# A change to a kernel

A Trainium2 kernel in raw Bass. Each change is traced through the code before it is run; then its result is given, and at the end why.

## The inputs

From the reference program:

~~~python
kernel_name = 'mk_gnn_resnorm_d1_gnn_r8_7ff9af'
~~~

The reference program's inputs, by name, type and shape:

~~~text
x: float32 [1250, 768]
src: int32 [40000]
dst: int32 [40000]
edge_type_3: int32 [40000]
L0_gnn_W1: float32 [3, 768, 768]
L0_gnn_q1: float32 [768, 4]
L0_gnn_k1: float32 [768, 4]
L0_gnn_b1: float32 [768]
L0_gnn_W2: float32 [3, 768, 768]
L0_gnn_q2: float32 [768, 1]
L0_gnn_k2: float32 [768, 1]
L0_gnn_b2: float32 [768]
~~~

## The kernel

This version passes the check below. Parts that the changes do not touch are left out, as marked.

~~~python
from contextlib import ExitStack
import concourse.bass as bass
from concourse import mybir
P = 128
F32 = mybir.dt.float32
F32R = mybir.dt.float32r
BF16 = mybir.dt.bfloat16
I32 = mybir.dt.int32
U32 = mybir.dt.uint32
U16 = mybir.dt.uint16
ALU = mybir.AluOpType
ACT = mybir.ActivationFunctionType
AX = mybir.AxisListType.X
SLOPE = 0.2
Z_EPS = 1e-16
LN_EPS = 1e-5
BIG = 1e30
CODE_DST = 8192
CODE_TYPE = 2048
WIN = 8
RUN = 3
GRAN = 32
def rgat(nc, x, src, dst, etype, W1, q1, k1, b1, W2, q2, k2, b2, out):
    N, F = x.shape
    E = src.shape[0]
    R = W1.shape[0]
    H = q1.shape[1]
    HD = F // H
    KT = F // P
    NT = (N + P - 1) // P
    NP = NT * P
    TAIL = N - (NT - 1) * P
    RS = R * NT
    HP = H // 2
    QC = 2 * R * H
    QC2 = 2 * R
    HF = F // 2
    EP = 125
    EC = E // EP
    NW = NP // WIN
    SW = NW // 2
    WM = RS * WIN
    RUNL = RUN * P
    NROW = E // GRAN
    PADL = RUNL
    XB = 2 * (HD + 1)
    DH = NP // 2
    DT = NT // 2
    XW = F + 2
    assert EP * EC == E and R == 3 and H == 4 and WM * 2 <= 512 and NW <= 2 * P and HD * 2 == HF
    code_d = nc.dram_tensor("code_d", [E + PADL], F32).ap()
    runs_d = nc.dram_tensor("runs_d", [NROW, RUNL], F32).ap()
    xr_d = nc.dram_tensor("xr_d", [RS, 2, P, XB], F32).ap()
    xr2_d = nc.dram_tensor("xr2_d", [RS, P, XW], F32).ap()
    ab_d = nc.dram_tensor("ab_d", [QC, NP], F32).ap()
    ab2_d = nc.dram_tensor("ab2_d", [QC2, NP], F32).ap()
    with ExitStack() as ctx:
        def sb(name, shape, dt=F32):
            return ctx.enter_context(nc.sbuf_tensor(name, shape, dt))
        def sem(name):
            return ctx.enter_context(nc.semaphore(name))
        Ct = sb("Ct", [P, RS, NP], U16)
        xT = sb("xT", [P, KT, NP])
        ident = sb("ident", [P, P])
# ... lines 65 to 87 left out
        ARENA = 22432
        ar = sb("arena", [P, ARENA])
        arena_at = nc.sbuf_base - ARENA * 4
        ps = [ctx.enter_context(nc.psum_tensor(f"ps{i}", [P, 512], F32)) for i in range(8)]
        def cut(at, n):
            assert at + n <= ARENA, (at, n)
            return ar[:, at:at + n]
        WS = KT * F
        wslot = [cut(i * WS, WS).rearrange("p (k f) -> p k f", k=KT) for i in range(2)]
        pos = [2 * WS]
        def take(n):
            pos[0] += n
            return cut(pos[0] - n, n)
        dsti, srci, eti = (take(EC).bitcast(I32) for _ in range(3))
        tmpf = take(EC)
        rowb = take(2 * EC).rearrange("p (s c) -> p s c", s=2)
        runb = take(2 * RUNL).rearrange("p (s c) -> p s c", s=2)
        NE = 2 * RUN * SW
        edi = take(NE).bitcast(I32)
# ... lines 107 to 110 left out
        G = take(NW)
        slo = take(NE)
        mcode = take(NE)
        slo_w = edi.bitcast(F32).rearrange("p (w t) -> p w t", t=RUN)
        NOH = 4 * RUN
        oh_s = take(NOH * P // 2).bitcast(BF16).rearrange("p (n s) -> p n s", n=NOH)
        ohs = [oh_s[:, i, :] for i in range(NOH)]
        ohm = [take(WM // 2).bitcast(BF16) for _ in range(NOH)]
        x_sb = Ct[:, :, :].rearrange("p a b -> p (a b)")[:, 0:2 * NT * F].bitcast(F32).rearrange("p (t f) -> p t f", t=NT)
        pos[0] = 2 * WS
        Mk = [take(H * NP).rearrange("p (h d) -> p h d", h=H) for _ in range(2)]
        cneg = [take(NP // 2).bitcast(BF16) for _ in range(2)]
        stg = [take(2 * XB) for _ in range(2)]
        WT = [s[:, 0:F] for s in stg]
        stg1 = [s.rearrange("p (a c) -> p a c", a=2) for s in stg]
        pos[0] = 0
        NX = 5
        e1 = [take(2 * DH).rearrange("p (h d) -> p h d", h=2) for _ in range(5)]
        e2 = [take(2 * DH).rearrange("p (h d) -> p h d", h=2) for _ in range(2)]
        xring = [take(XB) for _ in range(NX)]
        hst = take(DT * HF).rearrange("p (t f) -> p t f", t=DT)
        hmn = take(DT * HF).rearrange("p (t f) -> p t f", t=DT)
        abr_at = pos[0]
        abr = take(R * 4 * DH).rearrange("p (r c d) -> p r c d", r=R, c=4)
        def take_r(name, n):
            pos[0] += -pos[0] % 8
            take(n)
            return nc.alloc_sbuf_tensor_at(name, [P, n], F32R, offset=arena_at + (pos[0] - n) * 4)
        WH = KT * HF
        w2raw = cut(abr_at, WH)
        pos[0] = abr_at + WH
        w2_hi, w2_lo = [take_r("w2_hi0", WH)], [take_r("w2_lo0", WH)]
        pos[0] = 0
        w2_hi.append(take_r("w2_hi1", WH))
        w2_lo.append(take_r("w2_lo1", WH))
        xt_hi = [take_r(f"xt_hi{i}", F) for i in range(2)]
        xt_lo = [take_r(f"xt_lo{i}", F) for i in range(2)]
        Mk2 = take(R * NP).rearrange("p (h d) -> p h d", h=R)
        cneg2 = [take(NP // 2).bitcast(BF16) for _ in range(2)]
        stg2 = [take(HF + 2) for _ in range(2)]
        assert pos[0] <= abr_at
        pos[0] = 0
        GT = 4
        ost = take(GT * F).rearrange("p (t f) -> p t f", t=GT)
        xres = take(GT * F).rearrange("p (t f) -> p t f", t=GT)
        g1 = [take(512) for _ in range(2)]
        g2 = [take(512) for _ in range(2)]
        g_hi = [take_r(f"g_hi{i}", 512) for i in range(2)]
        g_lo = [take_r(f"g_lo{i}", 512) for i in range(2)]
        x_hi = [take_r(f"x_hi{i}", XW + XW % 8) for i in range(2)]
        x_lo = [take_r(f"x_lo{i}", XW + XW % 8) for i in range(2)]
        st6 = take(GT * 12).rearrange("p (t s) -> p t s", t=GT)
        mv = take(GT * 2).rearrange("p (t s) -> p t s", t=GT)
        assert pos[0] <= abr_at
        pos[0] = abr_at
        ab2r = take(R * 2 * 512).rearrange("p (r c d) -> p r c d", r=R, c=2)
        x2ring = [take(XW) for _ in range(NX)]
        names = """edges_in x_in qv_in bias_in consts x_zero code_ready pad_ready code_out runs_out ranks row_ready
        rows_in off_ready runs_in run_tr ed_ready flag_sum flag_tot flag_ready x_tr xt_ready wt_tr wt_ready wq_done
        wq_ready qk_done qk_ready oh c_done c_ready fb_built fb_used fb_done fb_free fb_c fb_evac
        t_done t_evac ones_in mk_step mk_cneg mk_ready mk_tr mk_red ab_ready ab_tr ab_rows ab_out
        e_ready e_max e2_free a_ready a_used g_done h_sum h_max o_sum h_lin h_exp h_ready h_tr ht_ready ht_free
        o_var o_std o_ready o_out chain pool_ready x_hi_ready x2_free xb_ready o_norm w2_in w2_hi_ready w2_ready
        xt_hi_ready xt_lo_ready""".split()
        S = {n: sem(n) for n in names}
        w_in = [sem(f"w_in{i}") for i in range(2)]
        xr_out = [sem(f"xr_out{i}") for i in range(2)]
        xr_in = [sem(f"xr_in{i}") for i in range(NX)]
        ab_in = [sem(f"ab_in{i}") for i in range(R)]
        xres_in = sem("xres_in")
        class Layer:
            pass
        def layer(H, qv, wqk, qk, ks, mk, mx, ab, C, abd, n):
            v = Layer()
            v.H, v.qv, v.wqk, v.qk, v.ks, v.mk, v.mx, v.ab, v.C, v.abd, v.n = H, qv, wqk, qk, ks, mk, mx, ab, C, abd, n
            v.units = [[(r, h) for h in range(H)] for r in range(R)] if H > 1 else [[(r, 0) for r in range(R)]]
            return v
        L1 = layer(H, qv1, wqk1, qk1t, ks1, mk1, mx1, ab1, QC, ab_d, 0)
        L2 = layer(1, qv2, wqk2, qk2t, ks2, mk2, mx2, ab2, QC2, ab2_d, 1)
        L1.M, L1.cneg, L1.rows = Mk, cneg, Mk[0][:, 0, :]
        L2.M, L2.cneg, L2.rows = [Mk2, Mk2], cneg2, Mk2[:, 0, :]
        WOFF = [0, 3, 6]
        NU = 2 * RS
        W2_AT = [3, 5]
        MK2_AT, AB2_AT = 47, 54
        GROUPS = [(0, 4), (4, 7), (7, 10)]
        BASE = [0, 0, 6]
        NG1 = 4
        NST = NG1 * RS
        RING = NX
        PAIRS = NW // 2
        LOGITS_AT = R * KT + 2
        T_AT = LOGITS_AT + NT
        MAX_AT = 8
        AB_AT = 12
        MK_AT = 5
        HT_AT = [0, 3, 6]
        HT_OUT_AT = [4, 7, 9]
        NB_X = 3 * KT
        def bank1(g, i):
            return ps[(DT * g + i) % 8]
        def ht_banks(g):
            return bank1(g + 1, DT), bank1(g + 1, DT + 1)
        def bank2(g, i, b):
            return ps[(BASE[g] + 2 * i + b) % 8]
        def group1(g):
            return g % 2, g // 2
        def store_out(sp, g):
            t0, t1 = GROUPS[g]
            for t in range(t0, t1):
                m = TAIL if t == NT - 1 else P
                sp.wait_ge(S["o_ready"], t + 1)
                sp.dma_start(out[t * P:t * P + m, :], ost[0:m, t - t0, :]).then_inc(S["o_out"], 16)
        def weights(n):
            return wslot[n % 2]
        def landed(n):
            return w_in[n % 2], 16 * (n // 2 + 1)
        def used(n):
            lay, r = n // 6, n % 3
            if n % 6 < 3:
                return S["wq_done"], (lay * R + r + 1) * KT
            return S["t_done"], (lay * R + r + 1) * NT
        block = ctx.enter_context(nc.Block())
        @block.sync
        def _(sp):
            for t, a in ((dsti, dst), (srci, src), (eti, etype)):
                sp.dma_start(t[0:EP, :], a.rearrange("(p c) -> p c", p=EP)).then_inc(S["edges_in"], 16)
            for q, k, t in ((q1, k1, qv1), (q2, k2, qv2)):
                h = t.shape[2] // 2
                sp.dma_start(t[:, :, 0:h], q.rearrange("(k p) h -> p k h", p=P), allow_slow_non_contiguous=True).then_inc(S["qv_in"], 16)
                sp.dma_start(t[:, :, h:2 * h], k.rearrange("(k p) h -> p k h", p=P), allow_slow_non_contiguous=True).then_inc(S["qv_in"], 16)
            sp.wait_ge(S["code_ready"], 1)
            sp.dma_start(code_d[0:E].rearrange("(p c) -> p c", p=EP), code[0:EP, :]).then_inc(S["code_out"], 16)
            sp.dma_start(code_d[E:E + PADL].rearrange("(a c) -> a c", a=1), f1[0:1, 0:PADL]).then_inc(S["code_out"], 16)
            sp.wait_ge(S["code_out"], 32)
            every = bass.AP(code_d.tensor, 0, [[GRAN, NROW], [1, RUNL]])
            sp.dma_start(runs_d[:, :], every).then_inc(S["runs_out"], 16)
            sp.wait_ge(S["x_zero"], 1)
            sp.dma_start(x_sb[:, 0:NT - 1, :], x[0:(NT - 1) * P, :].rearrange("(t p) f -> p t f", p=P)).then_inc(S["x_in"], 16)
            sp.dma_start(x_sb[0:TAIL, NT - 1, :], x[(NT - 1) * P:N, :]).then_inc(S["x_in"], 16)
            def load_w(n):
                if n >= 2:
                    sp.wait_ge(*used(n - 2))
                w = (W1, W1, W2)[n // 3][n % 3]
                sp.dma_start(weights(n), w.rearrange("(k p) f -> p k f", p=P)).then_inc(w_in[n % 2], 16)
            def load_w2(h):
                if h:
                    sp.wait_ge(S["w2_ready"], 2 * h)
                w = W2[h // 2].rearrange("(k p) f -> p k f", p=P)[:, :, (h % 2) * HF:(h % 2 + 1) * HF]
                sp.dma_start(w2raw.rearrange("p (k f) -> p k f", k=KT), w).then_inc(S["w2_in"], 16)
            load_w(0)
            load_w(1)
            for t, a in ((b1b, b1), (b2b, b2)):
                sp.dma_start(t[:, :], a.rearrange("(a f) -> a f", a=1).broadcast_to([P, F])).then_inc(S["bias_in"], 16)
            for n in range(2, 5):
                load_w(n)
            for n in range(RS):
                sp.wait_ge(S["t_evac"], n + 1)
                sp.dma_start(xr_d[n].rearrange("a p c -> p a c"), stg1[n % 2]).then_inc(xr_out[n % 2], 16)
                if n % NT == NT - 1:
                    load_w(5 + n // NT)
            def ab_store(lay):
                sp.wait_ge(S["ab_rows"], lay.n + 1)
                sp.dma_start(lay.abd[:, :], lay.rows[0:lay.C, :]).then_inc(S["ab_out"], 16)
                sp.wait_ge(S["ab_out"], 16 * (lay.n + 1))
            load_w(8)
            ab_store(L1)
            for i in range(2):
                sp.wait_ge(xr_out[i], 16 * RS // 2)
            def load_ab1(g, r):
                hp, dh = group1(g)
                c = r * 8 + hp * 4
                sp.dma_start(abr[:, r, :, :], ab_d[c:c + 4, dh * DH:(dh + 1) * DH].partition_broadcast(P)).then_inc(ab_in[r], 16)
# ... lines 284 to 287 left out
            for g in range(NG1):
                hp, dh = group1(g)
                for r in range(R):
                    with sp.Fori(0, NT // NX) as j:
                        for i in range(NX):
                            sp.wait_ge(S["a_used"], j * NX + ((g * R + r) * NT + i + 1))
                            sp.dma_start(xring[i], xr_d[bass.ds(j * NX + (r * NT + i), 1), hp].squeeze(0)).then_inc(xr_in[i], 16)
                    sp.wait_ge(S["e_ready"], (g * R + r + 1) * NT)
                    if g + 1 < NG1:
                        load_ab1(g + 1, r)
                    elif r == 0:
                        load_w2(0)
            def load_ab2(g, r):
                t0, t1 = GROUPS[g]
                w = (t1 - t0) * P
                sp.dma_start(ab2r[:, r, :, 0:w], ab2_d[r * 2:r * 2 + 2, t0 * P:t1 * P].partition_broadcast(P)).then_inc(ab_in[r], 16)
            load_w2(1)
            for u in range(NU):
                n, b = u // (2 * NT) * NT + u % NT, u // NT % 2
                sp.wait_ge(S["t_evac"], RS + u + 1)
                w = HF + 2 - 2 * b
                sp.dma_start(xr2_d[n][:, b * (HF + 2):b * (HF + 2) + w], stg2[u % 2][:, 0:w]).then_inc(xr_out[u % 2], 16)
                if u % NT == W2_AT[-1] + 1 and u // NT + 2 < 2 * R:
                    load_w2(u // NT + 2)
                if u == AB2_AT + 1:
                    ab_store(L2)
                    for r in range(R):
                        load_ab2(0, r)
            for i in range(2):
                sp.wait_ge(xr_out[i], 16 * (RS // 2 + NU // 2))
            def load_x(g):
                for t in range(*GROUPS[g]):
                    m = TAIL if t == NT - 1 else P
                    sp.dma_start(xres[0:m, t - GROUPS[g][0], :], x[t * P:t * P + m, :]).then_inc(xres_in, 16)
            for g, (t0, t1) in enumerate(GROUPS):
                for r in range(R):
                    with sp.Fori(0, NT // NX) as j:
                        for i in range(NX):
                            sp.wait_ge(S["x2_free"], j * NX + ((g * R + r) * NT + i + 1))
                            sp.dma_start(x2ring[i], xr2_d[bass.ds(j * NX + (r * NT + i), 1)].squeeze(0)).then_inc(xr_in[i], 16)
                    if g + 1 < len(GROUPS):
                        sp.wait_ge(S["e_ready"], NST + (g * R + r + 1) * NT)
                        load_ab2(g + 1, r)
                    if r == 0:
                        if g:
                            sp.wait_ge(S["o_sum"], t0)
                        else:
                            sp.wait_ge(S["t_done"], RS + NU)
                        load_x(g)
                    if r == 1 and g:
                        store_out(sp, g - 1)
            store_out(sp, len(GROUPS) - 1)
            sp.wait_ge(S["o_out"], 16 * NT)
        @block.gpsimd
        def _(pool):
            nc.gpsimd.memset(ident[:, :], 0.0).then_inc(S["pool_ready"], 1)
            pool.wait_ge(S["pool_ready"], 1)
            io = dict(allow_small_or_imprecise_dtypes=True)
            nc.gpsimd.affine_select(out=ident[:, :], in_=ident[:, :], compare_op=ALU.not_equal, fill=1.0,
                                    base=0, pattern=[[-1, P]], channel_multiplier=1).then_inc(S["consts"], 1)
            nc.gpsimd.iota(wrow, [[1, NW]], base=0, channel_multiplier=0, **io).then_inc(S["consts"], 1)
            nc.gpsimd.iota(small[:, 0:2], [[SW, 2]], base=0, channel_multiplier=1, **io).then_inc(S["consts"], 1)
            nc.gpsimd.memset(onesf[:, :], 1.0).then_inc(S["consts"], 1)
            nc.gpsimd.iota(wid, [[SW, 2], [0, RUN], [1, SW]], base=0, channel_multiplier=0, **io).then_inc(S["consts"], 1)
            nc.gpsimd.iota(i_m[:, :], [[1, WM]], base=0, channel_multiplier=0, **io).then_inc(S["consts"], 1)
            nc.gpsimd.iota(i_s[:, :], [[1, P]], base=0, channel_multiplier=0, **io).then_inc(S["consts"], 1)
            nc.gpsimd.memset(zm[:, :], 0.0).then_inc(S["consts"], 1)
            pool.wait_ge(S["code_out"], 32)
            pool.wait_ge(S["row_ready"], 1)
            for s in range(2):
                nc.gpsimd.indirect_dma_start(rowb[0:SW, s, :], None, code_d[0:E].rearrange("(p c) -> p c", c=EC),
                                             bass.IndirectOffsetOnAxis(smalli[0:SW, s:s + 1], 0)).then_inc(S["rows_in"], 16)
            pool.wait_ge(S["off_ready"], 1)
            pool.wait_ge(S["runs_out"], 16)
            for s in range(2):
                nc.gpsimd.indirect_dma_start(runb[0:SW, s, :], None, runs_d[:, :],
                                             bass.IndirectOffsetOnAxis(smalli[0:SW, 2 + s:3 + s], 0)).then_inc(S["runs_in"], 16)
            pool.wait_ge(S["wq_done"], R * KT)
            for s in range(2):
                nc.gpsimd.memset(stg1[s].rearrange("p a (h c) -> p a h c", h=2)[:, :, :, HD], 1.0).then_inc(S["ones_in"], 1)
            for g in range(NG1 - 1):
                pool.wait_ge(S["h_sum"], DT * (g + 1))
                nc.gpsimd.tensor_scalar(hmn, hst, 0.0, None, ALU.min).then_inc(S["h_lin"], 1)
                nc.gpsimd.tensor_scalar(hst, hst, 0.0, -1.0, ALU.max, ALU.add).then_inc(S["h_max"], 1)
                pool.wait_ge(S["h_max"], g + 1)
                pool.wait_ge(S["h_exp"], g + 1)
                nc.gpsimd.tensor_tensor(hst, hst, hmn, ALU.add).then_inc(S["h_ready"], 1)
            pool.wait_ge(S["h_tr"], 3 * NG1)
            for s in range(2):
                nc.gpsimd.memset(stg2[s][:, HF:HF + 2], 1.0).then_inc(S["ones_in"], 1)
            pool.wait_ge(S["bias_in"], 32)
            for g, (t0, t1) in enumerate(GROUPS):
                pool.wait_ge(xres_in, 16 * t1)
                for t in range(t0, t1):
                    m = TAIL if t == NT - 1 else P
                    nc.gpsimd.tensor_tensor(xres[0:m, t - t0, :], xres[0:m, t - t0, :], b2b[0:m, :], ALU.add).then_inc(S["xb_ready"], 1)
        @block.scalar
        def _(act):
            copy = ACT.Copy
            n = 0
            for kt in range(KT):
                for t0 in range(0, NT, 4):
                    w = min(4, NT - t0) * P
                    act.wait_ge(S["x_tr"], n + 1)
                    nc.scalar.activation(xT[:, kt, t0 * P:t0 * P + w], ps[n % 2][:, 0:w], copy).then_inc(S["xt_ready"], 1)
                    n += 1
            def wq_out(lay, i):
                act.wait_ge(S["wq_done"], lay.n * R * KT + i + 1)
                r, kt = i // KT, i % KT
                o = lay.wqk[:, kt, :].rearrange("p (a r h) -> p a r h", a=2, r=R)[:, :, r, :]
                nc.scalar.activation(o, ps[6 + i % 2][:, 0:2 * lay.H].rearrange("p (a h) -> p a h", a=2), copy).then_inc(S["wq_ready"], 1)
            def wt_out(lay, i):
                act.wait_ge(S["wt_tr"], lay.n * R * KT + i + 1)
                if i >= 2:
                    act.wait_ge(S["wq_done"], lay.n * R * KT + i - 1)
                for b in range(2):
                    last = nc.scalar.activation(WT[i % 2][:, b * HF:(b + 1) * HF], ps[2 + 2 * (i % 2) + b][:, 0:HF], copy)
                last.then_inc(S["wt_ready"], 1)
            def logits(lay):
                act.wait_ge(S["qk_done"], (lay.n + 1) * NT)
                v = ps[6][:, 0:NT * lay.C].rearrange("p (t c) -> p t c", t=NT)
                nc.scalar.activation(lay.qk[:, :, :], v, copy)
                nc.scalar.activation(lay.ks[:, :, :], v[:, :, lay.C // 2:], copy, scale=SLOPE).then_inc(S["qk_ready"], 1)
            def transform_out(n):
                if n == 0:
                    act.wait_ge(S["ones_in"], 2)
                act.wait_ge(S["t_done"], n + 1)
                if n >= 2:
                    act.wait_ge(xr_out[n % 2], 16 * (n // 2))
                for b in range(2):
                    o = stg1[n % 2][:, b, :].rearrange("p (h c) -> p h c", h=2)[:, :, 0:HD]
                    last = nc.scalar.activation(o, ps[2 + 2 * (n % 2) + b][:, 0:HF].rearrange("p (h c) -> p h c", h=2), copy)
                last.then_inc(S["t_evac"], 1)
            act.sem_inc(S["c_ready"], 2)
# ... lines 422 to 436 left out
            def ab_rows(lay):
                act.wait_ge(S["ab_tr"], lay.n + 1)
                for b in range(3):
                    w = min(512, NP - 512 * b)
                    last = nc.scalar.activation(lay.rows[0:lay.C, b * 512:b * 512 + w], ps[(0, 1, 6)[b]][0:lay.C, 0:w], copy)
                last.then_inc(S["ab_rows"], 1)
            for n in range((PAIRS - 1 - T_AT) // KT, RS):
                transform_out(n)
            for i in range(2):
                act.wait_ge(xr_out[i], 16 * RS // 2)
            for i in range(R * KT + 1):
                if i < R * KT:
# ... lines 449 to 453 left out
            def ht_out(g, c):
                hp, dh = group1(g)
                a, b = ht_banks(g)
                act.wait_ge(S["h_tr"], 3 * g + c + 1)
                nc.scalar.activation(xT[:, hp * 3 + c, dh * DH:dh * DH + 512], a[:, :], copy)
                nc.scalar.activation(xT[:, hp * 3 + c, dh * DH + 512:(dh + 1) * DH], b[:, 0:DH - 512], copy).then_inc(S["ht_ready"], 1)
            def exp_min(g):
                act.wait_ge(S["h_lin"], g + 1)
                nc.scalar.activation(hmn, hmn, ACT.Exp).then_inc(S["h_exp"], 1)
# ... lines 463 to 479 left out
            def w2_upper(h, i):
                o = slice(i * WH // 2, (i + 1) * WH // 2)
                act.wait_ge(S["w2_in"], 16 * (h + 1))
                if h >= 2:
                    act.wait_ge(S["t_done"], RS + (h - 1) * NT)
                nc.scalar.activation(w2_hi[h % 2][:, o], w2raw[:, o], copy).then_inc(S["w2_hi_ready"], 1)
            def xt_upper(u):
                if u >= 2:
                    act.wait_ge(S["t_done"], RS + u - 1)
                t = u % NT
                nc.scalar.activation(xt_hi[u % 2][:, :].rearrange("p (k s) -> p k s", k=KT), xT[:, :, t * P:(t + 1) * P], copy).then_inc(S["xt_hi_ready"], 1)
            def unit_out(u):
                act.wait_ge(S["t_done"], RS + u + 1)
                if u == 0:
                    act.wait_ge(S["ones_in"], 4)
                if u >= 2:
                    act.wait_ge(xr_out[u % 2], 16 * (RS // 2 + u // 2))
                nc.scalar.activation(stg2[u % 2][:, 0:HF], ps[2 + u % 2][:, 0:HF], copy).then_inc(S["t_evac"], 1)
            for i in range(2):
                w2_upper(0, i)
# ... lines 500 to 518 left out
            def deviations(g, i0, i1):
                act.wait_ge(S["o_var"], GROUPS[g][0] + i1)
                nc.scalar.activation(mv[:, i0:i1, 1], mv[:, i0:i1, 1], ACT.Sqrt).then_inc(S["o_std"], i1 - i0)
            def normalise(g, i):
                t = GROUPS[g][0] + i
                act.wait_ge(S["o_norm"], t + 1)
                nc.scalar.activation(ost[:, i, :], ost[:, i, :], ACT.Identity, bias=mv[:, i, 0:1], scale=mv[:, i, 1:2]).then_inc(S["o_ready"], 1)
            for g, (t0, t1) in enumerate(GROUPS):
                w = (t1 - t0) * P
                for r in range(R):
                    act.wait_ge(ab_in[r], 16 * (NG1 + g + 1))
                    for t in range(NT):
# ... lines 531 to 533 left out
                        nc.scalar.activation(g2[t % 2][:, 0:w], ab2r[:, r, 1, 0:w], ACT.Exp, bias=ks2[:, t, r:r + 1]).then_inc(S["e_ready"], 1)
                        act.wait_ge(xr_in[t % NX], 16 * (step // NX + 1))
                        act.wait_ge(S["a_used"], RING + step - 1)
                        nc.scalar.activation(x_hi[t % 2][:, 0:XW], x2ring[t % NX], copy).then_inc(S["x_hi_ready"], 1)
                        if (r, t) == (1, 0) and g:
                            deviations(g - 1, 0, GROUPS[g - 1][1] - GROUPS[g - 1][0])
                        if r == 1 and g and 0 <= t - 4 < GROUPS[g - 1][1] - GROUPS[g - 1][0]:
                            normalise(g - 1, t - 4)
            g, n = len(GROUPS) - 1, GROUPS[-1][1] - GROUPS[-1][0]
            for i in range(n):
                deviations(g, i, i + 1)
                if i:
                    normalise(g, i - 1)
            normalise(g, n - 1)
        @block.tensor
        def _(pe):
            mm = nc.tensor.matmul
            pe.wait_ge(S["consts"], 8)
            pe.wait_ge(S["ranks"], 1)
            for s in range(2):
                last = mm(ps[7][0:SW, s:s + 1], G[0:EP, s * SW:(s + 1) * SW], onesf[0:EP, 0:1], start=True, stop=True)
            last.then_inc(S["ranks"], 1)
            pe.wait_ge(S["x_in"], 32)
            n = 0
            for kt in range(KT):
                for t0 in range(0, NT, 4):
                    if n >= 2:
                        pe.wait_ge(S["xt_ready"], n - 1)
                    for t in range(t0, min(t0 + 4, NT)):
                        last = nc.tensor.transpose(ps[n % 2][:, (t - t0) * P:(t - t0 + 1) * P], x_sb[:, t, kt * P:(kt + 1) * P], ident[:, :])
                    last.then_inc(S["x_tr"], 1)
                    n += 1
            def wt_transposes(lay, i):
                r, kt = i // KT, i % KT
                n = WOFF[2 * lay.n] + r
                if kt == 0:
                    pe.wait_ge(*landed(n))
                if i >= 2:
                    pe.wait_ge(S["wt_ready"], lay.n * R * KT + i - 1)
                elif lay is L2:
                    pe.wait_ge(S["t_evac"], RS)
                for ft in range(KT):
                    last = nc.tensor.transpose(ps[2 + 2 * (i % 2) + ft // 3][:, (ft % 3) * P:(ft % 3 + 1) * P],
                                               weights(n)[:, kt, ft * P:(ft + 1) * P], ident[:, :])
                last.then_inc(S["wt_tr"], 1)
            def wq_product(lay, i):
                pe.wait_ge(S["wt_ready"], lay.n * R * KT + i + 1)
                if i >= 2:
                    pe.wait_ge(S["wq_ready"], lay.n * R * KT + i - 1)
                elif lay is L1:
                    pe.wait_ge(S["flag_ready"], 1)
                    pe.wait_ge(S["qv_in"], 64)
                else:
                    pe.wait_ge(S["mk_red"], NT)
                for ft in range(KT):
# ... lines 589 to 591 left out
            def logits(lay, t):
                if t == 0:
                    pe.wait_ge(S["wq_ready"], (lay.n + 1) * R * KT)
                for kt in range(KT):
                    last = mm(ps[6][:, t * lay.C:(t + 1) * lay.C], xT[:, kt, t * P:(t + 1) * P], lay.wqk[:, kt, :],
                              start=kt == 0, stop=kt == KT - 1)
                last.then_inc(S["qk_done"], 1)
            def transform_tile(r, t, kt):
                i = r * NT + t
                if kt == 0:
                    if t == 0:
                        pe.wait_ge(*landed(WOFF[1] + r))
                    if i >= 2:
                        pe.wait_ge(S["t_evac"], i - 1)
                    else:
                        pe.wait_ge(S["wt_ready"], R * KT)
                for b in range(2):
                    last = mm(ps[2 + 2 * (t % 2) + b][:, 0:HF], xT[:, kt, t * P:(t + 1) * P],
                              weights(WOFF[1] + r)[:, kt, b * HF:(b + 1) * HF], start=kt == 0, stop=kt == KT - 1)
                if kt == KT - 1:
                    last.then_inc(S["t_done"], 1)
            def transform(r, t0=0):
                for t in range(t0, NT):
                    for kt in range(KT):
                        transform_tile(r, t, kt)
            def unit(u):
                h = u // NT
                if u % NT == 0:
                    pe.wait_ge(S["w2_ready"], 2 * (h + 1))
                pe.wait_ge(S["xt_lo_ready"], u + 1)
                if u >= 2:
                    pe.wait_ge(S["t_evac"], RS + u - 1)
                for kt in range(KT):
                    for n, (a, w) in enumerate(((xt_hi, w2_hi), (xt_hi, w2_lo), (xt_lo, w2_hi))):
                        last = mm(ps[2 + u % 2][:, 0:HF], a[u % 2][:, kt * P:(kt + 1) * P], w[h % 2][:, kt * HF:(kt + 1) * HF],
                                  start=kt == 0 and n == 0, stop=kt == KT - 1 and n == 2)
                last.then_inc(S["t_done"], 1)
            pe.wait_ge(S["runs_in"], 32)
            for s in range(2):
                for t in range(RUN):
                    c = (s * RUN + t) * SW
                    last = nc.tensor.transpose(ps[7][:, c:c + SW], runb[0:SW, s, t * P:(t + 1) * P], ident[0:SW, 0:SW])
            last.then_inc(S["run_tr"], 1)
            pe.wait_ge(S["flag_sum"], 1)
            mm(ps[7][0:1, 0:1], small[:, 8:9], onesf[:, 0:1], start=True, stop=True).then_inc(S["flag_tot"], 1)
            pe.sem_inc(S["c_done"], 2)
            pe.wait_ge(S["xt_ready"], NB_X)
            for pair in range(PAIRS):
                h = pair % 2
                pe.wait_ge(S["oh"], pair + 1)
                pe.wait_ge(S["c_ready"], pair + 1)
                for c in range(2):
                    for t in range(RUN):
                        n = (h * 2 + c) * RUN + t
                        last = mm(ps[h][:, c * WM:(c + 1) * WM], ohs[n], ohm[n], start=t == 0, stop=t == RUN - 1)
                last.then_inc(S["c_done"], 1)
                if pair < R * KT:
                    wt_transposes(L1, pair)
                if 0 <= pair - 2 < R * KT:
                    wq_product(L1, pair - 2)
                if LOGITS_AT <= pair < T_AT:
# ... lines 653 to 656 left out
            held = pe.value_load(smalli[0:1, 4:5], min_val=0, max_val=E)
            with pe.If(held < E):
                pe.wait_ge(S["c_ready"], NW // 2 + 2)
                with pe.Fori(0, NW) as w:
                    pe.wait_ge(S["fb_free"], w + 1)
                    mm(ps[0][:, 0:WM], zm[:, 0:P], zm[:, 0:WM], start=True, stop=False, skip_group_check=True)
                    with pe.Fori(0, EC // 4) as j:
                        pe.wait_ge(S["fb_built"], w * (EC // 4) + j + 1)
                        for t in range(4):
# ... lines 666 to 670 left out
            def mk_transpose(lay, u, t):
                u0 = u if lay is L1 else R
                if t == 0:
                    pe.wait_ge(S["mk_step"], (u + 1) * NT * H if lay is L1 else RS * (H + 1))
                i = u0 * NT + t
                if i >= 2:
                    pe.wait_ge(S["mk_red"], i - 1)
                for c in range(len(lay.units[u])):
                    last = nc.tensor.transpose(ps[6 + i % 2][:, c * P:(c + 1) * P], lay.M[u0 % 2][:, c, t * P:(t + 1) * P], ident[:, :])
                last.then_inc(S["mk_tr"], 1)
            def mk_transposes(lay, u):
                for t in range(NT):
                    mk_transpose(lay, u, t)
            def ab_transposes(lay, wq):
                pe.wait_ge(S["ab_ready"], lay.n + 1)
                pe.wait_ge(S["wq_ready"], wq)
                for t in range(NT):
                    last = nc.tensor.transpose(ps[(0, 1, 6)[t // 4]][0:lay.C, (t % 4) * P:(t % 4 + 1) * P], lay.ab[:, t, :], ident[:, :])
                last.then_inc(S["ab_tr"], 1)
# ... lines 690 to 714 left out
            def h_transposes(g, c):
                a, b = ht_banks(g)
                pe.wait_ge(S["h_ready"], g + 1 + (c if g == NG1 - 1 else 0))
                if 3 * g + c:
                    pe.wait_ge(S["ht_ready"], 3 * g + c)
                for t in range(DT):
                    last = nc.tensor.transpose((a, b)[t // 4][:, (t % 4) * P:(t % 4 + 1) * P], hst[:, t, c * P:(c + 1) * P], ident[:, :])
                last.then_inc(S["h_tr"], 1)
# ... lines 723 to 725 left out
            for g in range(NG1):
# ... lines 727 to 732 left out
                def step(r, t):
                    pe.wait_ge(S["a_ready"], r * NT + (g * RS + t + 1))
                    pe.wait_ge(xr_in[t % NX], r * (16 * NT // NX) + 16 * (g * RS // NX + t // NX + 1))
                    for h in range(2):
                        for i in range(DT):
                            o = h * (HD + 1)
                            last = mm(bank1(g, i)[:, o:o + HD + 1], e1[t % 5][:, h, i * P:(i + 1) * P], xring[t % NX][:, o:o + HD + 1],
                                      start=False, stop=True, skip_group_check=True)
                    last.then_inc(S["a_used"], 1)
# ... lines 742 to 760 left out
            pe.wait_ge(S["ab_rows"], 2)
            pe.wait_ge(S["t_evac"], RS + NU)
            for g, (t0, t1) in enumerate(GROUPS):
                for i in range(t1 - t0):
                    if g:
                        pe.wait_ge(S["o_sum"], GROUPS[g - 1][0] + (i + 1 if g == 1 else max(i, 1)))
                    for b in range(2):
                        mm(bank2(g, i, b)[:, 0:HF + 2], zm[:, 0:P], zm[:, 0:HF + 2], start=True, stop=False, skip_group_check=True)
# ... lines 769 to 779 left out
        def _(dve):
            V = nc.vector
            links = [0]
            def link(ins):
                links[0] += 1
                ins.then_inc(S["chain"], 1)
                dve.wait_ge(S["chain"], links[0])
            V.memset(x_sb[:, NT - 1, :], 0.0).then_inc(S["x_zero"], 1)
            V.memset(f1[0:1, 0:PADL], float(2047 * CODE_DST)).then_inc(S["chain"], 1)
            links[0] += 1
            dve.wait_ge(S["edges_in"], 48)
# ... lines 791 to 798 left out
            link(V.tensor_scalar(small[0:SW, 4:6], ps[7][0:SW, 0:2], -1.0, 0.0, ALU.add, ALU.max))
            V.tensor_copy(smalli[0:SW, 0:2], small[0:SW, 4:6]).then_inc(S["row_ready"], 1)
            dve.wait_ge(S["rows_in"], 32)
            for s in range(2):
                link(V.tensor_scalar(tmpf[0:SW, :], rowb[0:SW, s, :], small[0:SW, 2 + s:3 + s], 0.0, ALU.is_lt, ALU.add,
# ... lines 804 to 806 left out
            link(V.tensor_copy(smalli[0:SW, 2:4], small[0:SW, 10:12]))
            V.tensor_scalar(smalli[0:SW, 2:4], smalli[0:SW, 2:4], GRAN.bit_length() - 1, None, ALU.logical_shift_right).then_inc(S["off_ready"], 1)
            def unpack(codes, p, n, dsth, dstl, rs, t0, t1, slo_o):
                link(V.tensor_scalar(t0, codes, P - 1, None, ALU.bitwise_and))
                link(V.tensor_copy(slo_o, t0))
                link(V.tensor_scalar(t0, codes, 7, 63, ALU.logical_shift_right, ALU.bitwise_and))
                link(V.tensor_scalar(t1, codes, 11, 3, ALU.logical_shift_right, ALU.bitwise_and))
                link(V.scalar_tensor_tensor(rs, t1, float(NT - 16), t0, ALU.mult, ALU.add))
                link(V.tensor_scalar(t0, codes, 13, WIN - 1, ALU.logical_shift_right, ALU.bitwise_and))
                link(V.scalar_tensor_tensor(rs, rs, float(WIN), t0, ALU.mult, ALU.add))
                link(V.tensor_scalar(t0, codes, 16, None, ALU.logical_shift_right))
                link(V.tensor_copy(dsth, t0))
            dve.wait_ge(S["run_tr"], 1)
            link(V.tensor_copy(edi, ps[7][:, 0:NE]))
            unpack(edi, P, NE, f0, None, f1, u0, u1, slo)
# ... lines 822 to 828 left out
            with dve.Fori(0, 2) as s:
                with dve.Fori(0, SW // 4) as j:
                    for h in range(2):
                        dve.wait_ge(S["c_done"], s * (SW // 2) + j * 2 + (h + 1))
                        w = slo_w[:, bass.ds(s * SW + j * 4 + h * 2, 2), :]
                        V.tensor_tensor(oh_s[:, h * 2 * RUN:(h + 1) * 2 * RUN, :].rearrange("p (c t) s -> p c t s", c=2),
# ... lines 835 to 867 left out
                dve.sem_inc(S["chain"], fb_links)
# ... lines 869 to 875 left out
                def mask(i):
                    if i >= 2:
                        dve.wait_ge(S["mk_step"], ends[i - 2])
                    V.tensor_scalar(lay.cneg[i % 2], Ct[:, i % RS, :], 0.0, -BIG, ALU.is_equal, ALU.mult).then_inc(S["mk_cneg"], 1)
# ... lines 880 to 900 left out
            def reduce(lay, u, t):
                u0 = u if lay is L1 else R
                n = len(lay.units[u])
                i = u0 * NT + t
                dve.wait_ge(S["mk_tr"], i + 1)
                o = lay.mk[:, t, u, :] if lay is L1 else lay.mk[:, t, :, 0]
                V.reduce_max(o, ps[6 + i % 2][:, 0:n * P].rearrange("p (c s) -> p c s", c=n), AX).then_inc(S["mk_red"], 1)
            def shifts(lay):
                dve.wait_ge(S["mk_red"], (R if lay is L1 else R + 1) * NT)
                H_ = lay.H
                q = lay.qk[:, :, 0:R * H_].rearrange("p t (r h) -> p t r h", r=R)
# ... lines 912 to 942 left out
            def attention1(g, r, t):
                hp, dh = group1(g)
                step = r * NT + (g * RS + t)
                dve.wait_ge(S["e_ready"], step + 1)
                V.tensor_tensor(e1[t % 5], e1[t % 5], e2[t % 2], ALU.max).then_inc(S["e2_free"], 1)
                dve.wait_ge(S["e2_free"], step + 3)
                cc = Ct[:, r * NT + t, dh * DH:(dh + 1) * DH].unsqueeze(1) if isinstance(r, int) else \
                    Ct[:, bass.ds(r * NT + t, 1), dh * DH:(dh + 1) * DH]
                V.scalar_tensor_tensor(e1[t % 5], e1[t % 5], 1.0, cc.broadcast_to([P, 2, DH]), ALU.min, ALU.mult).then_inc(S["a_ready"], 1)
            def rows1(g):
                hp, dh = group1(g)
# ... lines 954 to 975 left out
            def w2_lower(h, i):
                o = slice(i * WH // 2, (i + 1) * WH // 2)
                dve.wait_ge(S["w2_hi_ready"], 2 * h + i + 1)
                V.tensor_tensor(w2_lo[h % 2][:, o], w2raw[:, o], w2_hi[h % 2][:, o], ALU.subtract).then_inc(S["w2_ready"], 1)
            def xt_lower(u):
                t = u % NT
                dve.wait_ge(S["xt_hi_ready"], u + 1)
                k6 = dict(k=KT)
                V.tensor_tensor(xt_lo[u % 2][:, :].rearrange("p (k s) -> p k s", **k6), xT[:, :, t * P:(t + 1) * P],
                                xt_hi[u % 2][:, :].rearrange("p (k s) -> p k s", **k6), ALU.subtract).then_inc(S["xt_lo_ready"], 1)
# ... lines 986 to 989 left out
            for c in range(3):
                o = slice(c * P, (c + 1) * P)
                V.tensor_scalar(hmn[:, :, o], hst[:, :, o], 0.0, None, ALU.min).then_inc(S["h_lin"], 1)
            for c in range(3):
                o = slice(c * P, (c + 1) * P)
# ... lines 995 to 1001 left out
            def mask2(i):
                if i >= 2:
                    dve.wait_ge(S["mk_step"], RS * H + i - 1)
                V.tensor_scalar(cneg2[i % 2], Ct[:, i, :], 0.0, -BIG, ALU.is_equal, ALU.mult).then_inc(S["mk_cneg"], 1)
# ... lines 1006 to 1032 left out
            def attention2(g, r, t):
# ... lines 1034 to 1042 left out
                hi, lo = g_hi[t % 2][:, 0:w], g_lo[t % 2][:, 0:w]
                V.tensor_copy(hi, v).then_inc(S["chain"], 1)
                links[0] += 1
                dve.wait_ge(S["x_hi_ready"], step - NST + 1)
                V.tensor_tensor(x_lo[t % 2][:, 0:XW], x2ring[t % NX], x_hi[t % 2][:, 0:XW], ALU.subtract).then_inc(S["x2_free"], 1)
                dve.wait_ge(S["chain"], links[0])
                V.tensor_tensor(lo, v, hi, ALU.subtract).then_inc(S["e2_free"], 1)
                dve.wait_ge(S["e2_free"], step + 3)
                dve.sem_inc(S["a_ready"], 1)
            z2 = small[:, 16:16 + GT]
            def rows2(g):
                t0, t1 = GROUPS[g]
                dve.wait_ge(S["a_used"], RING + NST + (g + 1) * RS)
                if g:
                    dve.wait_ge(S["o_out"], 16 * t0)
                for i in range(t1 - t0):
                    last = V.tensor_scalar(z2[:, i:i + 1], bank2(g, i, 0)[:, HF:HF + 1], Z_EPS, None, ALU.add)
                link(last)
                link(V.reciprocal(z2[:, 0:t1 - t0], z2[:, 0:t1 - t0]))
                for i in range(t1 - t0):
                    k = TAIL if t0 + i == NT - 1 else P
                    dve.wait_ge(S["xb_ready"], t0 + i + 1)
                    for b in range(2):
                        last = V.scalar_tensor_tensor(ost[0:k, i, b * HF:(b + 1) * HF], bank2(g, i, b)[0:k, 0:HF], z2[0:k, i:i + 1],
# ... lines 1067 to 1072 left out
            def statistics(g, i0, i1):
                dve.wait_ge(S["o_sum"], GROUPS[g][0] + i1)
                for i in range(i0, i1):
                    for b in range(2):
                        last = V.bn_stats(st6[:, i, b * 6:(b + 1) * 6], ost[:, i, b * HF:(b + 1) * HF])
                link(last)
                for i in range(i0, i1):
                    last = V.bn_aggr(mv[:, i, :], st6[:, i, :])
                link(last)
                V.tensor_scalar(mv[:, i0:i1, 1], mv[:, i0:i1, 1], LN_EPS, None, ALU.add).then_inc(S["o_var"], i1 - i0)
            def scales(g, i0, i1):
                dve.wait_ge(S["o_std"], GROUPS[g][0] + i1)
                link(V.reciprocal(mv[:, i0:i1, 1], mv[:, i0:i1, 1]))
                V.scalar_tensor_tensor(mv[:, i0:i1, 0], mv[:, i0:i1, 0], -1.0, mv[:, i0:i1, 1], ALU.mult, ALU.mult).then_inc(S["o_norm"], i1 - i0)
            dve.sem_inc(S["x2_free"], NX)
            for g in range(len(GROUPS)):
# ... lines 1089 to 1102 left out
_INS = ["x", "src", "dst", "edge_type_3", "L0_gnn_W1", "L0_gnn_q1", "L0_gnn_k1", "L0_gnn_b1",
        "L0_gnn_W2", "L0_gnn_q2", "L0_gnn_k2", "L0_gnn_b2"]
def kernel(**inputs):
# ... lines 1106 to 1111 left out
    for name in _INS:
        a = _np.ascontiguousarray(inputs[name])
        arrays[f"in_{name}"] = a
        args.append(nc.dram_tensor(f"in_{name}", a.shape, _mybir.dt.from_np(a.dtype), kind="ExternalInput").ap())
    out = nc.dram_tensor("out", inputs["x"].shape, _mybir.dt.float32, kind="ExternalOutput").ap()
# ... lines 1117 to 1120 left out
~~~

## The check

Each version is built for the chip and then run in the instruction-level simulator with its race detector on. The run must end, and the outputs must be finite and agree with the reference within bounds. A version can fail by a data race, a semaphore race, a deadlock, NaN or inf, wrong values, a read of memory that it has not written, or a refusal by the build. The simulator fills memory that was never written with NaN and refuses most reads of bytes that still belong to an earlier tile.

## Change 1, to the kernel above

~~~diff
--- before.py
+++ after.py
@@ -170,7 +170,7 @@
         wq_ready qk_done qk_ready oh c_done c_ready fb_built fb_used fb_done fb_free fb_c fb_evac
         t_done t_evac ones_in mk_step mk_cneg mk_ready mk_tr mk_red ab_ready ab_tr ab_rows ab_out
         e_ready e_max e2_free a_ready a_used g_done h_sum h_max o_sum h_lin h_exp h_ready h_tr ht_ready ht_free
-        o_var o_std o_ready o_out chain pool_ready x_hi_ready x2_free xb_ready o_norm w2_in w2_hi_ready w2_ready
+        o_var o_std o_ready o_out chain pool_ready x_hi_ready x2_free xb_ready o_norm x_rest w2_in w2_hi_ready w2_ready
         xt_hi_ready xt_lo_ready""".split()
         S = {n: sem(n) for n in names}
         w_in = [sem(f"w_in{i}") for i in range(2)]
@@ -206,6 +206,7 @@
         MK_AT = 5
         HT_AT = [0, 3, 6]
         HT_OUT_AT = [4, 7, 9]
+        XG = 4
         NB_X = 3 * KT
         def bank1(g, i):
             return ps[(DT * g + i) % 8]
@@ -246,8 +247,11 @@
             every = bass.AP(code_d.tensor, 0, [[GRAN, NROW], [1, RUNL]])
             sp.dma_start(runs_d[:, :], every).then_inc(S["runs_out"], 16)
             sp.wait_ge(S["x_zero"], 1)
-            sp.dma_start(x_sb[:, 0:NT - 1, :], x[0:(NT - 1) * P, :].rearrange("(t p) f -> p t f", p=P)).then_inc(S["x_in"], 16)
-            sp.dma_start(x_sb[0:TAIL, NT - 1, :], x[(NT - 1) * P:N, :]).then_inc(S["x_in"], 16)
+            sp.wait_ge(S["rows_in"], 32)
+            sp.dma_start(x_sb[:, 0:XG, :], x[0:XG * P, :].rearrange("(t p) f -> p t f", p=P)).then_inc(S["x_in"], 16)
+            sp.wait_ge(S["runs_in"], 32)
+            sp.dma_start(x_sb[:, XG:NT - 1, :], x[XG * P:(NT - 1) * P, :].rearrange("(t p) f -> p t f", p=P)).then_inc(S["x_rest"], 16)
+            sp.dma_start(x_sb[0:TAIL, NT - 1, :], x[(NT - 1) * P:N, :]).then_inc(S["x_rest"], 16)
             def load_w(n):
                 if n >= 2:
                     sp.wait_ge(*used(n - 2))
@@ -313,15 +317,21 @@
                     ab_store(L2)
                     for r in range(R):
                         load_ab2(0, r)
-            for i in range(2):
-                sp.wait_ge(xr_out[i], 16 * (RS // 2 + NU // 2))
+                if u == NU - 4:
+                    for i in range(2):
+                        sp.wait_ge(xr_out[i], 16 * (RS // 2 + NT))
+                    for i in range(NX):
+                        sp.dma_start(x2ring[i], xr2_d[i]).then_inc(xr_in[i], 16)
             def load_x(g):
                 for t in range(*GROUPS[g]):
                     m = TAIL if t == NT - 1 else P
                     sp.dma_start(xres[0:m, t - GROUPS[g][0], :], x[t * P:t * P + m, :]).then_inc(xres_in, 16)
             for g, (t0, t1) in enumerate(GROUPS):
                 for r in range(R):
-                    with sp.Fori(0, NT // NX) as j:
+                    if (g, r) == (0, 1):
+                        for i in range(2):
+                            sp.wait_ge(xr_out[i], 16 * (RS // 2 + NU // 2))
+                    with sp.Fori(1 if (g, r) == (0, 0) else 0, NT // NX) as j:
                         for i in range(NX):
                             sp.wait_ge(S["x2_free"], j * NX + ((g * R + r) * NT + i + 1))
                             sp.dma_start(x2ring[i], xr2_d[bass.ds(j * NX + (r * NT + i), 1)].squeeze(0)).then_inc(xr_in[i], 16)
@@ -385,9 +395,9 @@
         def _(act):
             copy = ACT.Copy
             n = 0
-            for kt in range(KT):
-                for t0 in range(0, NT, 4):
-                    w = min(4, NT - t0) * P
+            for t0 in range(0, NT, XG):
+                for kt in range(KT):
+                    w = min(XG, NT - t0) * P
                     act.wait_ge(S["x_tr"], n + 1)
                     nc.scalar.activation(xT[:, kt, t0 * P:t0 * P + w], ps[n % 2][:, 0:w], copy).then_inc(S["xt_ready"], 1)
                     n += 1
@@ -553,13 +563,22 @@
             for s in range(2):
                 last = mm(ps[7][0:SW, s:s + 1], G[0:EP, s * SW:(s + 1) * SW], onesf[0:EP, 0:1], start=True, stop=True)
             last.then_inc(S["ranks"], 1)
-            pe.wait_ge(S["x_in"], 32)
             n = 0
-            for kt in range(KT):
-                for t0 in range(0, NT, 4):
+            for t0 in range(0, NT, XG):
+                if t0 == 0:
+                    pe.wait_ge(S["x_in"], 16)
+                if t0 == XG:
+                    pe.wait_ge(S["runs_in"], 32)
+                    for s in range(2):
+                        for t in range(RUN):
+                            c = (s * RUN + t) * SW
+                            last = nc.tensor.transpose(ps[7][:, c:c + SW], runb[0:SW, s, t * P:(t + 1) * P], ident[0:SW, 0:SW])
+                    last.then_inc(S["run_tr"], 1)
+                    pe.wait_ge(S["x_rest"], 32)
+                for kt in range(KT):
                     if n >= 2:
                         pe.wait_ge(S["xt_ready"], n - 1)
-                    for t in range(t0, min(t0 + 4, NT)):
+                    for t in range(t0, min(t0 + XG, NT)):
                         last = nc.tensor.transpose(ps[n % 2][:, (t - t0) * P:(t - t0 + 1) * P], x_sb[:, t, kt * P:(kt + 1) * P], ident[:, :])
                     last.then_inc(S["x_tr"], 1)
                     n += 1
@@ -626,12 +645,6 @@
                         last = mm(ps[2 + u % 2][:, 0:HF], a[u % 2][:, kt * P:(kt + 1) * P], w[h % 2][:, kt * HF:(kt + 1) * HF],
                                   start=kt == 0 and n == 0, stop=kt == KT - 1 and n == 2)
                 last.then_inc(S["t_done"], 1)
-            pe.wait_ge(S["runs_in"], 32)
-            for s in range(2):
-                for t in range(RUN):
-                    c = (s * RUN + t) * SW
-                    last = nc.tensor.transpose(ps[7][:, c:c + SW], runb[0:SW, s, t * P:(t + 1) * P], ident[0:SW, 0:SW])
-            last.then_inc(S["run_tr"], 1)
             pe.wait_ge(S["flag_sum"], 1)
             mm(ps[7][0:1, 0:1], small[:, 8:9], onesf[:, 0:1], start=True, stop=True).then_inc(S["flag_tot"], 1)
             pe.sem_inc(S["c_done"], 2)
~~~

### Trace

1. The diff, hunk by hunk.
- Names: `x_rest` is a new semaphore.
- Constant: `XG = 4`.
- sync, x load: one 9-tile DMA becomes tiles 0-3 (`x_in`, 16) and tiles 4-8 plus the tail (`x_rest`, 32), behind new waits on `rows_in` 32 and `runs_in` 32.
- sync, layer 2: the full `xr_out` wait moves to (g, r) = (0, 1). At `u == NU - 4` a weaker `xr_out` wait is followed by five loads of `x2ring[i]` raising `xr_in[i]`. The (0, 0) `Fori` starts at 1.
- scalar: the `xT` evacuation loops are swapped, t0 outer and kt inner.
- tensor: the same swap; the `runb` transposes into `ps[7]` move to `t0 == XG`.
- tensor: the old `runs_in` block is removed.

2. Sizes. `hp * 3 + c` indexes KT, so KT = 6, F = 768, HF = 384; `GROUPS` ends at 10, so NT = 10. Then RS = 30, NU = 60, NX = 5, XW = 770, WH = 2304, NST = 120.

3. Can the new sync waits deadlock? `rows_in` needs `code_out` 32, issued earlier on sync, and `row_ready`, which needs the PE rank matmuls, issued before `x_in` is awaited. `runs_in` needs `off_ready` (after `rows_in`) and `runs_out`, whose DMA sync issues before the new waits. None needs x or a weight. PE waits for `x_in` 16, does six batches with ACT answering, then waits for `runs_in`, then `x_rest` 32. Sync issues the x parts without waiting for PE. There is no cycle.

4. Do the swapped loops match? PE and ACT both run t0 = 0, 4, 8 outside and kt = 0..5 inside. n = 0 is (0, 0), n = 6 is (4, 0), n = 17 is (8, 5) with w = 256. Banks are `ps[n % 2]` on both. PE waits for `xt_ready` n-1, so bank n%2 was evacuated. The total of 18 equals `NB_X` = 3 * KT. The memset of tile 9 precedes the tail DMA through `x_zero`.

5. `x_sb` aliases `Ct`, and `run_tr` now fires before the x transposes end. Can `Ct` be overwritten early? A pair's counts are produced after `pe.wait_ge(S["xt_ready"], NB_X)`, and evacuation of counts can only follow those matmuls. DVE's printed work after `run_tr` writes `edi`, `f0`, `f1`, `slo` and one-hots, which are arena bytes and not `Ct`. The evacuation lines themselves are omitted.

6. `ps[7]`: the ranks are read by DVE before `off_ready`, hence before `runs_in`. DVE's copy to `edi` may overlap later x transposes, but those use banks 0 and 1. The flag matmul waits for `flag_sum`. The bank is clean.

7. Prefetch source. At u = 56 sync waits for both `xr_out` at 16 * (15 + 10) = 400. Unit u stores row u//20*10 + u%10, so rows 0-9 are units 0-19, ten per parity. Could partial increments of several DMAs meet 400? `unit_out` waits for `xr_out[u % 2]` at 16 * (15 + u//2) before refilling the stage, so at most one store per semaphore is in flight. The Trainium skill's DMA page wants exactly one in-flight user per count. Rows 0-9 have landed. The (0, 0) pass with j = 1 reads rows 5-9, covered; rows 10 upward come after the full wait at (0, 1).

8. Prefetch destination. `ab2r` takes 3072 columns from `abr_at`; `x2ring` covers about abr_at+3072 to +6922. That overlaps `w2_hi[0]` and `w2_lo[0]` (about +2304 to +6912). Their last use is h = 4, units 40-49. Sync has seen `t_evac` RS+57, which follows `t_done` of unit 56. Half h = 5 uses index 1, in the low arena. No live bytes are hit.

9. Counts. Layer 1 gives each `xr_in` 4 * 30 / 5 = 24 loads; the prefetch is the 25th, as ACT's step 120 asks: 16 * (120//5 + 1) = 400. The skipped trip waited for `x2_free` 1-5, met by `dve.sem_inc(S["x2_free"], NX)`; j = 1 waits for 6-10, the releases of steps 0-4.

10. What else did the moved `xr_out` wait protect? Before, every `xr_in` of layer 2 came after all 60 stores had finished reading `stg2`. Lay out the bytes in columns from 0. First layout: `w2_hi[1]` to 2304, `w2_lo[1]` to 4608, `xt_hi` to 6144, `xt_lo` to 7680, `Mk2` to 11520, `cneg2` to 12800, `stg2[0]` 12800-13186, `stg2[1]` 13186-13572.
Second layout: `ost` to 3072, `xres` to 6144, `g1` to 7168, `g2` to 8192, `g_hi` to 9216, `g_lo` to 10240, `x_hi[0]` 10240-11012, `x_hi[1]` 11016-11788, `x_lo[0]` 11792-12564, `x_lo[1]` 12568-13340. So `x_lo[1]` lies over all of `stg2[0]` and part of `stg2[1]`.

11. Is the first write of `x_lo[1]` ordered after the stores of units 58 and 59? Those read `stg2[0]` and `stg2[1]` by DMA and signal only `xr_out`. DVE at t = 1 waits for `x_hi_ready`, then writes `V.tensor_tensor(x_lo[t % 2][:, 0:XW], ...)`. ACT raised that after `xr_in[1]` at 400, now met by the prefetch issued after store 56 and before stores 57-59. ACT's `unit_out(59)` waits for store 57 and `unit_out(58)` for store 56; neither waits for 58 or 59.
ACT's `ab_in` loads were issued at u = 55. Its `a_used` wait at step 121 asks 5 + 121 - 1 = 125, the ring credit plus layer 1's 120, so it brings nothing from these stores. PE's `t_evac` RS+NU says the stage was filled, not that the DMA has read it. The full wait on sync now gates only loads for r = 1, from step 130 on.

12. Other edges that could close this: ACT lines 500 to 518 and DVE lines 1034 to 1042 and 1089 to 1102 are omitted. The earlier code needed no `xr_out` wait there, since `xr_in` carried the order. No printed line supplies one. ACT's `x_hi` overlaps `Mk2` and `cneg2` only, and `load_x(0)` touches neither stage.

13. Forecast. The first half (x split, loop swap, `ps[7]` move) closes, and so do the prefetch's own source, destination and counts. What remains is the write of `x_lo[1]` at step 1 of layer 2 against the DMA reads of `stg2` for units 58 and 59, which the old wait ordered and the prefetch bypasses. A data race is expected there unless an omitted line waits for the last stores.

Verdict before the run: it fails with a data race (chance of passing: 21 in 100).

### Result

The version failed with a data race.

~~~text
RaceCondition: Single-core race (core 0)
WRITE(x_lo1_64) without proper synchronization with prior op READ(arena) that updates xr_out0 to 720, but this WRITE only waited on xr_out0 >= 704. The prior op is SDMA packets on HWDGE queue of SP (qSPDynamicHW) engines 0,1,2,3,4,5,6,7,8,9,10,11,12,13,14,15 (#260 on engine 0).
Prior Instruction I-1071 :  SP DMACopy wait:S[t_evac]>=89 out=[dt.float32@xr2_d_set+2760066:[[770, 128], [1, 384]]] in=[dt.float32@arena_set+12800:[[22432, 128], [1, 384]]] queue=qSPDynamicHW mode=Copy oob_is_err=True cce_op=AluOpType.bypass single_packet=False ant_dge_precooked=True  update:S[xr_out0]+=16
Current Instruction I-11201 : DVE TensorTensor wait:S[x_hi_ready]>=2 out=[dt.float32r@x_lo1_64_set:[[772, 128], [1, 770]]] in=[dt.float32@arena_set+18572:[[22432, 128], [1, 770]], dt.float32r@x_hi1_62_set:[[772, 128], [1, 770]]] op=AluOpType.subtract  update:S[x2_free]++1
~~~

## Trying a fix

Steps 10 and 11 of the trace already found this fault. The current instruction writes `x_lo1_64`, that is `x_lo[1]`; the prior store reads `stg2[0]` at arena+12800 for unit 58 and ends `xr_out0` at 720, where DVE is ordered only behind 704.

~~~diff
--- before.py
+++ after.py
@@ -1058,4 +1058,7 @@
                 links[0] += 1
                 dve.wait_ge(S["x_hi_ready"], step - NST + 1)
+                if (g, r, t) == (0, 0, 1):
+                    for i in range(2):
+                        dve.wait_ge(xr_out[i], 16 * (RS // 2 + NU // 2))
                 V.tensor_tensor(x_lo[t % 2][:, 0:XW], x2ring[t % NX], x_hi[t % 2][:, 0:XW], ALU.subtract).then_inc(S["x2_free"], 1)
                 dve.wait_ge(S["chain"], links[0])
~~~

Both semaphores end at 16 * (15 + 30) = 720, so the first write of `x_lo[1]` follows every read of `stg2`, including unit 59's. The later `st6` and `mv` writes, also over `stg2[1]`, inherit that order on DVE. Stores 58 and 59 need no layer 2 step, so no cycle appears. The left-out calls of `attention2` likely pass plain integers, as `links` needs. A second hidden race is the main risk. Chance of passing: 88 in 100.

The patched version passed the check.

The run confirms, in the simulator and not on a chip, that the race is gone and no second fault shows. Both waits cure the fault: `x_lo[1]` covers `stg2[0]` and the first columns of `stg2[1]`. Unit 59's wait was not tested alone. The prefetch stays; the rest of DVE's step 1 gives up its overlap with the last stores. That `attention2` gets plain integers was a guess at left-out calls; the pass bears it out for this step, since without a match the waits would not be built and the race would remain.

## Why change 1 failed

Before the change, the full `xr_out` wait stood ahead of every layer 2 load into `x2ring`, so `xr_in` carried the order to ACT, then through `x_hi_ready` to DVE. The rule comes from the code and message: the completion of a DMA's read must reach the compute engine that overwrites its source. The Trainium skill's DMA page says only the full count shows completion, so a chip could store overwritten rows to `xr2_d`.

The trace in hindsight. Steps 10 and 11 decided it: the byte layout put `x_lo[1]` over `stg2`, and the walk of waits showed no edge from stores 58 and 59. Step 3's "Sync issues the x parts without waiting for PE" holds only for the transposes: by the same step, `rows_in` hangs on PE's rank matmuls. The finding of no cycle stands.

Step 5 rested on left-out lines: where `f0` and `f1` live and how counts are evacuated are not printed. Its list of DVE's writes also leaves out `u0` and `u1`, which the printed call of `unpack` writes and whose place is not printed either. Step 12 relied on unseen ACT and DVE lines; the first result settles that none of them orders this write after store 58. Store 59 against the tail of `x_lo[1]` is the same fault by the layout of step 10, but the message does not name it. The patched version keeps the x split, the loop swap, the `ps[7]` move and the prefetch, and its pass settles them together for the simulator.

To carry over. When a prefetch is issued ahead of a completion wait, list every buffer overlay that the old wait protected through the semaphore the prefetch raises, besides the prefetch's own source and destination, and add up the aliased byte ranges.
